# Prologue, first projection unit: the PE matmuls run as two column halves, each with its own wait on the layer-norm blocks

A Trainium2 kernel in raw Bass, reviewed for correctness before it was run.

## The reference

~~~python
import numpy as np
import jax
import jax.numpy as jnp
def _softmax(x, axis=-1):
    return jax.nn.softmax(x, axis=axis)
def _gelu(x):
    return jax.nn.gelu(x, approximate=True)
def _silu(x):
    return jax.nn.silu(x)
def _sigmoid(x):
    return jax.nn.sigmoid(x)
def _layernorm(x, axis=-1, eps=1e-05):
    m = jnp.mean(x, axis=axis, keepdims=True)
    v = jnp.var(x, axis=axis, keepdims=True)
    return (x - m) / jnp.sqrt(v + eps)
def _scatter_add(tgt, idx, src, axis=0):
    return tgt.at[idx].add(src)
def _segment_sum(src, seg, n):
    return jax.ops.segment_sum(src, seg, n)
kernel_name = 'mk_recurrent_d1_jaxref_r8_1c3a9b'
def setup_inputs(seed: int=0):
    np.random.seed(seed)
    _w = jnp.asarray
    def _L0_attn_setup():
        import jax, jax.numpy as jnp
        import numpy as np
        B, S, EMB = (2, 256, 512)
        NHEADS, KVHEADS, HEAD_D = (32, 8, 128)
        SPLITS = (NHEADS * HEAD_D, KVHEADS * HEAD_D, KVHEADS * HEAD_D)
        key = jax.random.key(seed)
        k1, k2, k3 = jax.random.split(key, 3)
        q = jax.random.normal(k1, (B, S, EMB), dtype=jnp.float32)
        w_qkv = jax.random.normal(k2, (sum(SPLITS), EMB), dtype=jnp.float32) * 0.02
        w_dense = jax.random.normal(k3, (EMB, NHEADS * HEAD_D), dtype=jnp.float32) * 0.02
        return {'q': q, 'w_qkv': w_qkv, 'w_dense': w_dense}
    _L0_attn_in = _L0_attn_setup()
    def _L0_ffn_setup():
        import jax, jax.numpy as jnp
        import numpy as np
        import math
        D = 512
        TOKENS = (4, 256)
        P = 0.8
        def conn_dense(kernel, x):
            w = jnp.where(kernel, jnp.asarray(1.0, x.dtype), jnp.asarray(-1.0, x.dtype))
            return x @ w
        def ei_dense(x, kernel, scale, p):
            in_dim = x.shape[-1]
            ne = round(in_dim * p)
            x_exc = x[..., :ne]
            x_inh = x[..., ne:]
            xx = jnp.concatenate([x_exc, -p / (1.0 - p) * x_inh], axis=-1)
            return scale * conn_dense(kernel, xx)
        key = jax.random.key(seed)
        ks = jax.random.split(key, 4)
        x = jax.random.normal(ks[0], (*TOKENS, D), dtype=jnp.float32)
        k0 = jax.random.bernoulli(ks[1], 0.5, (D, D))
        k1 = jax.random.bernoulli(ks[2], 0.5, (D, D))
        k2 = jax.random.bernoulli(ks[3], 0.5, (D, D))
        s = jnp.asarray(1.0 / math.sqrt(D), dtype=jnp.float32)
        return {'x': x, 'k0': k0, 's0': s, 'k1': k1, 's1': s, 'k2': k2, 's2': s}
    _L0_ffn_in = _L0_ffn_setup()
    _d = {'L0_attn_q': _L0_attn_in['q'], 'L0_attn_w_qkv': _L0_attn_in['w_qkv'], 'L0_attn_w_dense': _L0_attn_in['w_dense'], 'L0_ffn_k0': _L0_ffn_in['k0'], 'L0_ffn_s0': _L0_ffn_in['s0'], 'L0_ffn_k1': _L0_ffn_in['k1'], 'L0_ffn_s1': _L0_ffn_in['s1'], 'L0_ffn_k2': _L0_ffn_in['k2'], 'L0_ffn_s2': _L0_ffn_in['s2']}
    _x0 = _d['L0_attn_q']
    _d['L0_attn_q'] = jax.random.normal(jax.random.fold_in(jax.random.key(seed), 1), (1, 1024, 512), dtype=_x0.dtype)
    del _x0
    return _d
def reference(L0_attn_q, L0_attn_w_qkv, L0_attn_w_dense, L0_ffn_k0, L0_ffn_s0, L0_ffn_k1, L0_ffn_s1, L0_ffn_k2, L0_ffn_s2):
    def _L0_attn_ref(q, w_qkv, w_dense):
        import jax, jax.numpy as jnp
        import numpy as np
        B, S, EMB = (2, 256, 512)
        NHEADS, KVHEADS, HEAD_D = (32, 8, 128)
        SPLITS = (NHEADS * HEAD_D, KVHEADS * HEAD_D, KVHEADS * HEAD_D)
        Bq, Sq, _ = q.shape
        qkv = q @ w_qkv.T
        qs, ks, vs = jnp.split(qkv, np.cumsum(SPLITS)[:-1], axis=-1)
        G = NHEADS // KVHEADS
        qh = qs.reshape(Bq, Sq, KVHEADS, G, HEAD_D)
        kh = ks.reshape(Bq, Sq, KVHEADS, HEAD_D)
        vh = vs.reshape(Bq, Sq, KVHEADS, HEAD_D)
        scale = 1.0 / jnp.sqrt(jnp.float32(HEAD_D))
        scores = jnp.einsum('bskgd,btkd->bkgst', qh, kh) * scale
        causal = jnp.tril(jnp.ones((Sq, Sq), dtype=bool))
        scores = jnp.where(causal, scores, jnp.finfo(scores.dtype).min)
        probs = jax.nn.softmax(scores, axis=-1)
        attn = jnp.einsum('bkgst,btkd->bskgd', probs, vh)
        attn = attn.reshape(Bq, Sq, NHEADS * HEAD_D)
        return attn @ w_dense.T
    def _L0_ffn_ref(x, k0, s0, k1, s1, k2, s2):
        import jax, jax.numpy as jnp
        import numpy as np
        import math
        D = 512
        TOKENS = (4, 256)
        P = 0.8
        def conn_dense(kernel, x):
            w = jnp.where(kernel, jnp.asarray(1.0, x.dtype), jnp.asarray(-1.0, x.dtype))
            return x @ w
        def ei_dense(x, kernel, scale, p):
            in_dim = x.shape[-1]
            ne = round(in_dim * p)
            x_exc = x[..., :ne]
            x_inh = x[..., ne:]
            xx = jnp.concatenate([x_exc, -p / (1.0 - p) * x_inh], axis=-1)
            return scale * conn_dense(kernel, xx)
        h = s0 * conn_dense(k0, x)
        h = jax.nn.relu(h) * 2.0
        h = ei_dense(h, k1, s1, P)
        h = jax.nn.relu(h) * 2.0
        return ei_dense(h, k2, s2, P)
    x = L0_attn_q
    xn = _layernorm(x, axis=-1)
    s = _L0_attn_ref(xn, L0_attn_w_qkv, L0_attn_w_dense)
    g = _silu(_L0_ffn_ref(xn, L0_ffn_k0, L0_ffn_s0, L0_ffn_k1, L0_ffn_s1, L0_ffn_k2, L0_ffn_s2))
    x = x + s * g
    return x
_drawn_inputs = setup_inputs
def setup_inputs(seed=0):
    import zlib
    import numpy as np
    out = dict(_drawn_inputs(seed))
    spreads = {}
    factors = {}
    for name, (base, spread) in spreads.items():
        noise = np.random.default_rng([zlib.crc32(name.encode()), seed]).standard_normal(out[name].shape)
        drawn = base * np.exp(spread * noise) if base else spread * noise
        out[name] = jnp.asarray(drawn.astype(out[name].dtype))
    for name, factor in factors.items():
        out[name] = (out[name] * factor).astype(out[name].dtype)
    return out
~~~

## The kernel before

This version passed the check below.

Parts that the change does not touch are left out, as marked.

~~~python
from contextlib import ExitStack
import concourse.bass as bass
from concourse import mybir
F32 = mybir.dt.float32
F32R = mybir.dt.float32r
BF16 = mybir.dt.bfloat16
U8 = mybir.dt.uint8
ACT = mybir.ActivationFunctionType
ALU = mybir.AluOpType
P = 128
S, E = 1024, 512
GROUPS, HEADS = 8, 4
BLOCKS = S // P
CHUNKS = E // P
HALF = S // 2
EPS = 1e-5
SCALE = float(P) ** -0.5
CONSTS = 9
WARM_UP = 36
MASKED = -1e37
BIG = 3e38
EXC = round(E * 0.8)
INH_FACTOR = -0.8 / (1.0 - 0.8)
RAW = 5
TURN_RING = 2
PT_RING = 4
ATTN_RING = 2
SILU_RING = 6
STAT_RING = 8
PIECES = ["q0", "q1", "q2", "q3", "v", "k"]
PRO_PIECES = len(PIECES)
BODY_PIECES = HEADS + PRO_PIECES
def tri(i):
    return i * (i + 1) // 2
TURNS = tri(BLOCKS)
SCORES = HEADS * BLOCKS
BUSY = 1e9
PASS, SHORT_PASS, SIGNAL = 0.216, 0.109, 0.21
# ... lines 39 to 63 left out
def whole(item):
    return item[:-1] if item[0] in ("unit", "dense", "hidden") else item
def plan(kind, leads):
    queues = pe_queues(kind)
# ... lines 68 to 81 left out
    def chain(at_time, steps, then):
        engine, name, duration = steps[0]
        rest = steps[1:]
        task(at_time, engine, name, duration,
             (lambda e: chain(e, rest, then)) if rest else (lambda e: then(e + SIGNAL)))
    def advance(until):
        while tasks:
# ... lines 89 to 96 left out
    def row(b):
        if ("dense", b) in there and ("final", b) in there and b not in rows:
            rows.append(b)
            last_row = b == BLOCKS - 1
            chain(max(there[("dense", b)], there[("final", b)]) - SIGNAL, [("dve", ("gate", b), 0.6)],
                  lambda e: (there.update({("gated", b): e}), chain(
                      e - SIGNAL, [("dve", ("add_x", b), 0.6) if last_row else
                                   ("pool", ("add_x", b), 1.22)], ended.append)))
    def free_bank(*names):
        return lambda e: bank.update({n: e for n in names})
    def ready(item):
        what = item[0]
        if what == "scores":
            i, h = item[1:]
            half = i // 4
            if i == 0 and h and ("dense", BLOCKS - 2, HEADS - 1) not in end:
                return None
            if i in (0, 4):
# ... lines 115 to 117 left out
            if ("turn", (i - 2) % BLOCKS, (i - 2) % BLOCKS) not in end \
                    and i != 1:
                return None
            return max([bank.get(("score", b), 0.0) for b in score_banks(i, h)]
                       + [there[("unit", p, half)] for p in ("k", f"q{h}") if i in (0, 4)])
        if what == "turn":
            i, j = item[1:]
            if i and ("norm", i, HEADS - 1) not in there:
                return None
            n = tri(i) + j
            if n >= PT_RING and ("weigh", *pairs[n - PT_RING]) not in end:
                return None
            return max(bank.get(("turn", n % 2), 0.0), there.get(("norm", i, HEADS - 1), 0.0))
        if what == "weigh":
            i, j = item[1:]
            if item not in there or ((i, j) == (4, 4) and ("vblocks", 1) not in there):
                return None
            if i == j and i >= ATTN_RING and ("dense", i - ATTN_RING, HEADS - 1) not in end:
                return None
            return max(there[item], bank.get("attn", 0.0) if j == 0 else 0.0,
                       there[("vblocks", 1)] if (i, j) == (4, 4) else 0.0)
        if what == "final":
            b = item[1]
            needs = [("hidden", 1, b // 4, CHUNKS - 1), ("hidden", 0, 1, CHUNKS - 1), ("built", 2)]
            if ("scores", BLOCKS - 1, HEADS - 1) not in end \
                    or ("vblocks", 1) not in end \
                    or (b >= SILU_RING and ("gated", b - SILU_RING) not in there) \
                    or any(n not in there for n in needs):
                return None
            return max([bank.get(("score", b % 4), 0.0)] + [there[n] for n in needs])
        if open_item is not None:
            return 0.0 if open_item == whole(item) else None
        needs = []
        if what == "dense":
            if kind == "body" and item[1] == BLOCKS - 2 \
                    and ("weigh", BLOCKS - 1, BLOCKS - 1) not in end:
                return None
            needs = [("attn", item[1])] + ([("split", f"wd{HEADS - 1}")] if item[1] == 0 else [])
        elif what == "vblocks":
            needs = [("unit", "v", item[1])]
            if item[1] == 0 and ("weigh", BLOCKS - 1, 3) not in end:
                return None
        elif what == "unit" and item[2] == 0:
            needs = [("split", item[1])]
            if ("scores", 7 if item[1] == "k" else 3, HEADS - 1) not in end:
                return None
        elif what == "hidden":
            _, layer, half, o, c = item
            needs = [("built", layer)]
            if layer == 0 and ("scores", 4 * half + 3, HEADS - 1) not in end:
                return None
            if layer == 1:
# ... lines 170 to 173 left out
    pairs = [(i, j) for i in range(BLOCKS) for j in range(i + 1)]
    splits = [f"wd{n}" for n in range(HEADS)] + ([] if kind == "last" else PIECES)
    last_split = -9.0
    while any(at[q] < len(queue) for q, queue in enumerate(queues)):
        advance(t)
        if splits and t - last_split > 2.0:
            piece = splits[0]
            if piece.startswith("wd") \
# ... lines 182 to 186 left out
        choice = [(q, ready(queue[at[q]])) for q, queue in enumerate(queues) if at[q] < len(queue)]
        now = [(done[q] / total[q] - leads[q], q) for q, r in choice if r is not None and r <= t]
        if not now:
            t += 0.04
# ... lines 191 to 209 left out
        elif what == "turn":
# ... lines 211 to 215 left out
            chain(t, [("act", ("hi", item), 0.48), ("dve", ("lo", item), 0.61)], turn_split_at)
        elif what == "weigh" and item[1] == item[2]:
            bank["attn"] = BUSY
            chain(t, [("act", ("hi", item), 0.48), ("dve", ("lo", item), 0.61)],
# ... lines 220 to 226 left out
        elif what in ("unit", "dense", "hidden", "vblocks"):
            open_item = whole(item) if what != "vblocks" and item[-1] < CHUNKS - 1 else None
            if open_item is None:
                w = whole(item)
                steps = [("act", ("hi", w), 0.48)] if has_hi(w) else []
                steps += [("dve", ("lo", w), 0.61)]
                bank["shared"] = BUSY
                if what == "hidden":
                    chain(t, steps, lambda e, w=w: (bank.update({"shared": e}), chain(
                        e, [("pool", ("low", w), 1.25)], lambda e2, w=w: there.update({w: e2}))))
                else:
                    chain(t, steps, lambda e, w=w: (bank.update({"shared": e}), there.update({w: e}),
                                                    row(w[1]) if kind == "last" else None))
                if kind == "last" and w == ("unit", "v", 1):
                    for layer in range(3):
                        chain(t, [("dve", ("build", layer), 2.2)],
# ... lines 243 to 248 left out
def score_banks(i, h):
    return [h] if (i + 1) * P <= E else [2 * (h % 2), 2 * (h % 2) + 1]
def has_hi(item):
    return item[0] in ("vblocks", "hidden") or (item[0] == "unit" and item[1] != "v")
def score_exps(i, h):
    n = HEADS * i + h
# ... lines 255 to 258 left out
    return n - back + 1
def prologue():
    unit = lambda piece: [("unit", piece, 0, c) for c in range(CHUNKS)]
    ln = lambda *blocks: [("ln", b) for b in blocks]
# ... lines 263 to 281 left out
ORDERS = {"prologue": prologue(),
          "body": plan("body", (-0.12, -0.22, -0.38, 0.04, -0.44, 0))[1],
          "last": plan("last", (-1.29, -0.41, -1.57, 0.54, 0.76, -0.26, -0.81))[1]}
ROWS = [i[1] for i in ORDERS["last"]["dve"] if i[0] == "gate"]
def shared(kind):
    return [whole(i) for i in ORDERS[kind]["pe"]
            if i[0] == "vblocks" or (i[0] in ("unit", "dense", "hidden") and i[-1] == CHUNKS - 1)]
PRO_SHARED, BODY_SHARED = len(shared("prologue")), len(shared("body"))
PRO_HI = sum(map(has_hi, shared("prologue")))
BODY_HI = sum(map(has_hi, shared("body")))
class Run:
    def __init__(self, kind, g, engine):
        pro = kind == "prologue"
        self.kind, self.g, self.items = kind, g, ORDERS[kind][engine]
        self.shared0 = 0 if pro else PRO_SHARED + BODY_SHARED * g
        self.hi0 = 0 if pro else PRO_HI + BODY_HI * g
        self.piece0 = 0 if pro else PRO_PIECES + BODY_PIECES * g
        self.order = shared(kind)
        self.his = [i for i in self.order if has_hi(i)]
        self.splits = [i[1][1] for i in ORDERS[kind]["act"] if i[0] == "hi" and i[1][0] == "split"]
    def bank_free(self, no):
        return no - 2 if self.kind == "prologue" else no - 1
    def shared_no(self, item):
        return self.shared0 + self.order.index(item) + 1
# ... lines 306 to 309 left out
    def score_no(self, i, h):
        return SCORES * (self.g + 1 if i == 0 else self.g) + HEADS * i + h + 1
    def raw_slot(self, piece):
        n = self.splits.index(piece)
        return (n if self.kind == "prologue" else PRO_PIECES + n) % RAW
    def raw_turn(self, piece):
        n = self.splits.index(piece)
        return n // RAW + 1 if self.kind == "prologue" else \
            (PRO_PIECES + n) // RAW + 1 + BODY_PIECES // RAW * self.g
LOAD_X_BEFORE = {0: (0, 1, 2, 3), 2: (4, 5), 3: (6, 7)}
K_PIECE = PRO_PIECES + BODY_PIECES * (GROUPS - 1) + HEADS
HIDDEN = [w for w in shared("last") if w[0] == "hidden"]
def build(nc, x_d, wqkv_d, wd_d, k_ds, s_ds, out_d):
    assert BODY_PIECES % RAW == 0
    assert TURNS % TURN_RING == 0 and TURNS % PT_RING == 0
    ctx = ExitStack()
    with ctx:
        def sb(name, shape, dt=F32):
            return ctx.enter_context(nc.sbuf_tensor(name, shape, dt))
        def ps(name, shape):
            return ctx.enter_context(nc.psum_tensor(name, shape, F32))
        def sem(name):
            return ctx.enter_context(nc.semaphore(name))
        xn_hi = sb("xn_hi", [P, CHUNKS, S], F32R)
        xn_lo = sb("xn_lo", [P, CHUNKS, S], F32R)
        y = sb("y", [P, BLOCKS, E])
        raw = sb("raw", [P, RAW, E])
        w_hi = sb("w_hi", [P, PRO_PIECES, CHUNKS, P], F32R)
        w_lo = sb("w_lo", [P, PRO_PIECES, CHUNKS, P], F32R)
        wd_hi = sb("wd_hi", [P, HEADS, E], F32R)
        wd_lo = sb("wd_lo", [P, HEADS, E], F32R)
# ... lines 341 to 374 left out
        H_SLOTS = [(K_PIECE - n) % RAW for n in (2, 1)]
        H_RING = len(H_SLOTS)
        w_rows = [w[:, :, :, :].rearrange("p n c d -> p n (c d)") for w in (w_hi, w_lo)]
        ffn_w = [[w_rows[0][:, c, :] for c in range(CHUNKS)], [w_rows[1][:, c, :] for c in range(CHUNKS)],
                 [w_rows[c // 2][:, CHUNKS + c % 2, :] for c in range(CHUNKS)]]
        silu = [vt[:, 0:E], vt[:, E:2 * E]] \
            + [raw[:, slot, :] for slot in ((K_PIECE + 1) % RAW, (K_PIECE + 2) % RAW, *H_SLOTS)]
        ffn_in = ((xn_hi, xn_lo), (q_hi, q_lo), (xn_hi, xn_lo))
        BANKS4 = 4
        ps_s = ps("ps_s", [P, BANKS4 * E])
# ... lines 385 to 393 left out
        def shared_bank(run, item):
            if run.kind == "prologue" and item in run.order and run.order.index(item) % 2:
                return ps_o
            return ps_m
# ... lines 398 to 407 left out
        ln_hi = sem("ln_hi")
        ln_lo = sem("ln_lo")
        xn_ready = sem("xn_ready")
        w_hi_done = sem("w_hi_done")
# ... lines 412 to 435 left out
        LN_STEPS = 6
        block = ctx.enter_context(nc.Block())
        @block.sync
        def _(sp):
# ... lines 440 to 442 left out
            def load(kind, g):
                run = Run(kind, g, "act")
                for n, piece in enumerate(run.splits):
                    if kind == "prologue" and n in LOAD_X_BEFORE:
                        load_x(*LOAD_X_BEFORE[n])
                    if kind != "prologue" or n >= RAW:
                        sp.wait_ge(w_split, run.piece0 + n + 1 - RAW)
                    if piece.startswith("wd"):
                        src = wd_d[bass.ds(g, 1), int(piece[2]), :, :]
                    else:
                        src = wqkv_d[bass.ds(g + 1, 1), PIECES.index(piece), :, :]
                    slot = run.raw_slot(piece)
                    sp.dma_start(raw[:, slot, :], src.rearrange("a p e -> (a p) e"))\
                      .then_inc(raw_loaded[slot], 16)
            load("prologue", -1)
            for n, s_d in enumerate(s_ds):
                sp.dma_start(scales[:, n:n + 1], s_d.partition_broadcast(P)).then_inc(scales_loaded, 16)
# ... lines 460 to 473 left out
            for n, b in enumerate(ROWS):
                if b == BLOCKS - 1:
                    sp.wait_ge(last_row_ready, 1)
                else:
                    sp.wait_ge(row_ready, n + 1)
                sp.dma_start(out_d[b * P:(b + 1) * P, :], y[:, b, :]).then_inc(stored, 16)
            sp.wait_ge(stored, 16 * BLOCKS)
        @block.gpsimd
        def _(pool):
# ... lines 483 to 497 left out
            def run(kind, g):
                r = Run(kind, g, "pool")
                for what, *item in r.items:
# ... lines 501 to 508 left out
                    elif what == "lo":
                        piece = item[0][1]
                        pool.wait_ge(w_hi_done, r.piece_no(piece))
                        hi, lo = (w[:, PIECES.index(piece), :, :].rearrange("p c d -> p (c d)")
                                  for w in (w_hi, w_lo))
                        pool.tensor_tensor(lo, raw[:, r.raw_slot(piece), :], hi, ALU.subtract)\
                            .then_inc(w_split, 1)
# ... lines 516 to 523 left out
                    elif what == "low":
                        _, layer, half, o = item[0]
                        hi, lo = ffn_in[layer + 1]
                        cols = slice(half * HALF, (half + 1) * HALF)
                        u = HIDDEN.index(item[0])
                        pool.wait_ge(shared_read, r.shared_no(item[0]))
                        pool.tensor_tensor(lo[:, o, cols], raw[:, H_SLOTS[u % H_RING], :],
                                           hi[:, o, cols], ALU.subtract).then_inc(hidden_lo, 1)
            run("prologue", -1)
            with pool.Fori(0, GROUPS - 1) as g:
                run("body", g)
            run("last", GROUPS - 1)
        @block.scalar
        def _(act):
            def run(kind, g):
                r = Run(kind, g, "act")
                for what, *item in r.items:
# ... lines 541 to 557 left out
                    if what == "root":
                        half = slice(item[0] * 4, item[0] * 4 + 4)
                        act.wait_ge(ln_step, LN_STEPS * item[0] + 1)
                        act.activation(std[:, half], var_eps[:, half], ACT.Sqrt).then_inc(ln_sqrt, 1)
# ... lines 562 to 565 left out
                    if name == "ln":
                        b = item[1]
                        act.wait_ge(ln_turned, b + 1)
                        act.activation(xn_hi[:, :, b * P:(b + 1) * P],
                                       banks4[:, b % BANKS4, :].rearrange("p (c t) -> p c t", t=P),
                                       ACT.Copy).then_inc(ln_hi, 1)
# ... lines 572 to 583 left out
                    elif name == "unit":
                        _, piece, half = item
                        cols = slice(half * HALF, (half + 1) * HALF)
                        act.wait_ge(shared_done, r.shared_no(item))
                        if piece == "k":
                            act.activation(k_hi[:, cols], bank[:, :], ACT.Copy).then_inc(shared_hi, 1)
                        else:
                            act.activation(q_hi[:, int(piece[1]), cols], bank[:, :], ACT.Copy,
                                           scale=SCALE).then_inc(shared_hi, 1)
                    elif name == "vblocks":
# ... lines 594 to 598 left out
                    elif name == "hidden":
                        _, layer, half, o = item
                        act.wait_ge(shared_done, r.shared_no(item))
                        act.activation(ffn_in[layer + 1][0][:, o, half * HALF:(half + 1) * HALF],
                                       bank[:, :], ACT.Relu, scale=scales_x2[:, layer:layer + 1])\
                            .then_inc(shared_hi, 1)
                    elif name == "split":
# ... lines 606 to 608 left out
                        if piece.startswith("wd"):
                            act.wait_ge(shared_done, r.shared0)
                            dst = wd_hi[:, int(piece[2]), :]
                        else:
                            if kind != "prologue":
                                act.wait_ge(shared_done, r.shared_no(("unit", piece, 1)))
                            dst = w_hi[:, PIECES.index(piece), :, :].rearrange("p c d -> p (c d)")
                        act.activation(dst, raw[:, slot, :], ACT.Copy).then_inc(w_hi_done, 1)
            run("prologue", -1)
            with act.Fori(0, GROUPS - 1) as g:
                run("body", g)
# ... lines 620 to 622 left out
        def _(dve):
            dve.memset(credit[:, 0:1], 0.0).then_inc(turn_split, TURN_RING)
            dve.memset(credit[:, 1:2], 0.0).then_inc(attn_split, 1)
            def moments(half):
                blocks = slice(half * 4, half * 4 + 4)
                base = LN_STEPS * half
                for b in range(BLOCKS)[blocks]:
# ... lines 630 to 649 left out
            def run(kind, g):
                r = Run(kind, g, "dve")
                for what, *item in r.items:
# ... lines 653 to 713 left out
                    if name == "ln":
                        b = item[1]
                        dve.wait_ge(ln_hi, b + 1)
                        dve.tensor_tensor(xn_lo[:, :, b * P:(b + 1) * P],
                                          banks4[:, b % BANKS4, :].rearrange("p (c t) -> p c t", t=P),
                                          xn_hi[:, :, b * P:(b + 1) * P], ALU.subtract)\
                            .then_inc(ln_lo, 1)
                    elif name == "turn":
                        _, i, j = item
# ... lines 723 to 726 left out
                            .then_inc(turn_split, 1)
                    elif name == "weigh":
                        i = item[1]
                        dve.wait_ge(attn_hi, BLOCKS * g + i + 1)
                        dve.tensor_tensor(at_lo[:, i % ATTN_RING, :, :],
                                          ps_o[:, :].rearrange("p (h t) -> p h t", t=P),
                                          at_hi[:, i % ATTN_RING, :, :], ALU.subtract)\
                            .then_inc(attn_split, 1)
                    elif name == "unit":
                        _, piece, half = item
                        cols = slice(half * HALF, (half + 1) * HALF)
                        if piece == "v":
                            dve.wait_ge(shared_done, r.shared_no(item))
                            dve.tensor_copy(vt[:, cols], bank[:, :]).then_inc(shared_read, 1)
                            continue
                        dve.wait_ge(shared_hi, r.hi_no(item))
                        if piece == "k":
                            dve.tensor_tensor(k_lo[:, cols], bank[:, :], k_hi[:, cols],
                                              ALU.subtract).then_inc(shared_read, 1)
                        else:
                            h = int(piece[1])
                            dve.scalar_tensor_tensor(out=q_lo[:, h, cols], in0=bank[:, :],
                                                     scalar=SCALE, in1=q_hi[:, h, cols],
                                                     op0=ALU.mult, op1=ALU.subtract)\
                                .then_inc(shared_read, 1)
                    elif name == "vblocks":
                        half = item[1]
                        dve.wait_ge(shared_hi, r.hi_no(item))
                        dve.tensor_tensor(v_lo[:, half * 4:half * 4 + 4, :],
                                          bank[:, :].rearrange("p (b d) -> p b d", d=P),
                                          v_hi[:, half * 4:half * 4 + 4, :], ALU.subtract)\
                            .then_inc(shared_read, 1)
                    elif name == "dense":
                        i = item[1]
                        dve.wait_ge(shared_done, r.shared_no(item))
                        dve.wait_ge(shared_read, r.shared_no(item) - 1)
                        dve.tensor_tensor(y[:, i, :], bank[:, :], y[:, i, :], ALU.add)\
                            .then_inc(shared_read, 1)
                    elif name == "hidden":
                        _, layer, half, o = item
                        u = HIDDEN.index(item)
                        dve.wait_ge(shared_hi, r.hi_no(item))
                        if u >= H_RING:
                            dve.wait_ge(hidden_lo, u + 1 - H_RING)
                        dve.tensor_scalar(raw[:, H_SLOTS[u % H_RING], :], bank[:, :],
                                          scales_x2[:, layer:layer + 1], 0.0, ALU.mult, ALU.max)\
                            .then_inc(shared_read, 1)
                    elif name == "split":
                        piece = item[1]
                        slot = r.raw_slot(piece)
                        dve.wait_ge(w_hi_done, r.piece_no(piece))
                        if piece.startswith("wd"):
                            hi, lo = (w[:, int(piece[2]), :] for w in (wd_hi, wd_lo))
                        else:
                            hi, lo = (w[:, PIECES.index(piece), :, :].rearrange("p c d -> p (c d)")
                                      for w in (w_hi, w_lo))
                        dve.tensor_tensor(lo, raw[:, slot, :], hi, ALU.subtract).then_inc(w_split, 1)
            def build_ffn_weights(layer):
                slot = (K_PIECE + layer) % RAW
                bits = raw[:, slot, :].bitcast(U8).rearrange("p (c o) -> p c o", o=E)
                dve.wait_ge(raw_loaded[slot], 16 * ((K_PIECE + layer) // RAW + 1))
                for c in range(CHUNKS):
                    scaled_part = layer > 0 and c == CHUNKS - 1
                    mul, add = (inh_mul[:, 0:1], inh_add[:, 0:1]) if scaled_part else (2.0, -1.0)
                    dve.tensor_scalar(ffn_w[layer][c], bits[:, c, :], mul, add,
                                      ALU.mult, ALU.add).then_inc(ffn_w_built, 1)
            run("prologue", -1)
            dve.wait_ge(w_split, PRO_PIECES)
            dve.wait_ge(consts, CONSTS)
            with dve.Fori(0, GROUPS - 1) as g:
                run("body", g)
            run("last", GROUPS - 1)
        @block.tensor
        def _(pe):
            def three(out, sta, mov, start, stop):
                (sta_hi, sta_lo), (mov_hi, mov_lo) = sta, mov
                pe.matmul(out, sta_hi, mov_hi, start=start, stop=False)
                pe.matmul(out, sta_hi, mov_lo, start=False, stop=False)
                return pe.matmul(out, sta_lo, mov_hi, start=False, stop=stop)
            pe.wait_ge(consts, 5)
            for _ in range(WARM_UP):
                pe.transpose(ps_t[0][:, 0, :], ident[:, :], ident[:, :])
            def run(kind, g):
                r = Run(kind, g, "pe")
                for item in r.items:
                    name = item[0]
                    bank = shared_bank(r, whole(item))
                    if name == "ln":
                        b = item[1]
                        pe.wait_ge(xn_ready, b + 1)
                        if b >= BANKS4:
                            pe.wait_ge(ln_lo, b + 1 - BANKS4)
                        for c in range(CHUNKS):
                            mm = pe.transpose(banks4[:, b % BANKS4, c * P:(c + 1) * P],
                                              x_sb[:, b, c * P:(c + 1) * P], ident[:, :])
                        mm.then_inc(ln_turned, 1)
                    elif name == "scores":
                        _, i, h = item
                        if kind == "prologue" and h == 0:
                            pe.wait_ge(ln_lo, BLOCKS)
                        if i in (0, 4):
                            pe.wait_ge(shared_read, r.shared0 + 1 + max(
                                r.order.index(("unit", p, i // 4)) for p in (f"q{h}", "k")))
                        if kind != "prologue":
                            pe.wait_ge(exp_done, r.score_no(i, h) - 1 - (HEADS * i + h)
                                       + score_exps(i, h))
                        rows = slice(i * P, (i + 1) * P)
                        banks = score_banks(i, h)
                        width = (i + 1) * P // len(banks)
                        for n, score_bank in enumerate(banks):
                            cols = slice(n * width, (n + 1) * width)
                            mm = three(banks4[:, score_bank, 0:width], (q_hi[:, h, rows], q_lo[:, h, rows]),
                                       (k_hi[:, cols], k_lo[:, cols]), True, True)
                        mm.then_inc(scores_done, 1)
                    elif name == "turn":
                        _, i, j = item
                        t = tri(i) + j
                        pe.wait_ge(turn_split, TURNS * g + t + 1)
                        if j == 0:
                            pe.wait_ge(normed, SCORES * g + HEADS * (i + 1))
                        for h in range(HEADS):
                            mm = pe.transpose(ps_t[t % TURN_RING][:, h, :],
                                              probs[i % 2][:, h, j * P:(j + 1) * P], ident[:, :])
                        mm.then_inc(turned, 1)
                    elif name == "weigh":
                        _, i, j = item
                        t = tri(i) + j
                        if (i, j) == (0, 0):
                            pe.wait_ge(shared_read, r.shared0)
                        if (i, j) == (4, 4):
                            pe.wait_ge(shared_read, r.shared_no(("vblocks", 1)))
                        if j == 0:
                            pe.wait_ge(attn_split, BLOCKS * g + i + 1)
                        pe.wait_ge(turn_split, TURNS * g + t + 1 + TURN_RING)
                        mm = three(ps_o[:, :], (v_hi[:, j, :], v_lo[:, j, :]),
                                   tuple(pt[:, t % PT_RING, :, :].rearrange("p h t -> p (h t)")
                                         for pt in (pt_hi, pt_lo)), j == 0, j == i)
                        if j == i:
                            mm.then_inc(weighed, 1)
                    elif name == "unit":
                        _, piece, half, c = item
                        no = r.shared_no(whole(item))
                        if c == 0:
                            if kind != "prologue" or no > 2:
                                pe.wait_ge(shared_read, r.bank_free(no))
                            elif no == 1:
                                pe.wait_ge(ln_lo, BLOCKS // 2)
                            if half == 0:
                                pe.wait_ge(w_split, r.piece_no(piece))
                        cols = slice(half * HALF, (half + 1) * HALF)
                        w = PIECES.index(piece)
                        mm = three(bank[:, :], (w_hi[:, w, c, :], w_lo[:, w, c, :]),
                                   (xn_hi[:, c, cols], xn_lo[:, c, cols]), c == 0, c == CHUNKS - 1)
                        if c == CHUNKS - 1:
                            mm.then_inc(shared_done, 1)
                    elif name == "vblocks":
                        half = item[1]
                        pe.wait_ge(shared_read, r.shared_no(item) - 1)
                        for n in range(4):
                            b = half * 4 + n
                            mm = pe.transpose(bank[:, n * P:(n + 1) * P], vt[:, b * P:(b + 1) * P],
                                              ident[:, :])
                        mm.then_inc(shared_done, 1)
                    elif name == "dense":
                        _, i, h = item
                        if h == 0:
                            pe.wait_ge(shared_read, r.shared_no(whole(item)) - 1)
                            pe.wait_ge(attn_split, BLOCKS * g + i + 2)
                            if i == 0:
                                pe.wait_ge(w_split, r.piece_no(f"wd{HEADS - 1}"))
                        mm = three(bank[:, :], (at_hi[:, i % ATTN_RING, h, :],
                                                at_lo[:, i % ATTN_RING, h, :]),
                                   (wd_hi[:, h, :], wd_lo[:, h, :]), h == 0, h == HEADS - 1)
                        if h == HEADS - 1:
                            mm.then_inc(shared_done, 1)
                    elif name == "final":
                        b = item[1]
                        if b == 0:
                            pe.wait_ge(ffn_w_built, CHUNKS * 3)
                            pe.wait_ge(exp_done, SCORES * GROUPS)
                        if b >= BANKS4:
                            pe.wait_ge(silu_done, b - BANKS4 + 1)
                        if b % 4 == 0:
                            pe.wait_ge(hidden_lo, HIDDEN.index(("hidden", 1, b // 4, CHUNKS - 1)) + 1)
                        for c in range(CHUNKS):
                            for part in (0, 1):
                                mm = pe.matmul(banks4[:, b % BANKS4, :],
                                               ffn_in[2][part][:, c, b * P:(b + 1) * P], ffn_w[2][c],
                                               start=(c == 0 and part == 0),
                                               stop=(c == CHUNKS - 1 and part == 1))
                        mm.then_inc(final_done, 1)
                    elif name == "hidden":
                        _, layer, half, o, c = item
                        if c == 0:
                            pe.wait_ge(shared_read, r.shared_no(whole(item)) - 1)
                            pe.wait_ge(ffn_w_built, CHUNKS * (layer + 1))
                            if layer:
                                pe.wait_ge(hidden_lo, HIDDEN.index(("hidden", 0, half, CHUNKS - 1)) + 1)
                        cols = slice(half * HALF, (half + 1) * HALF)
                        for part in (0, 1):
                            mm = pe.matmul(bank[:, :], ffn_w[layer][c][:, o * P:(o + 1) * P],
                                           ffn_in[layer][part][:, c, cols],
                                           start=(c == 0 and part == 0),
                                           stop=(c == CHUNKS - 1 and part == 1))
                        if c == CHUNKS - 1:
                            mm.then_inc(shared_done, 1)
            run("prologue", -1)
            with pe.Fori(0, GROUPS - 1) as g:
                run("body", g)
            run("last", GROUPS - 1)
def kernel(**inputs):
    import numpy as np
    import concourse.bacc as bacc
    from concourse.bass_utils import run_bass_kernel_spmd
    x = np.ascontiguousarray(inputs["L0_attn_q"]).reshape(S, E)
    w = np.asarray(inputs["L0_attn_w_qkv"])
    wq = w[:GROUPS * HEADS * P].reshape(GROUPS, HEADS, P, CHUNKS, P)
    wk = w[GROUPS * HEADS * P:][:GROUPS * P].reshape(GROUPS, 1, P, CHUNKS, P)
    wv = w[(GROUPS * HEADS + GROUPS) * P:].reshape(GROUPS, 1, P, CHUNKS, P)
    wqkv = np.ascontiguousarray(np.concatenate([wq, wv, wk], 1).transpose(0, 1, 4, 3, 2))
    wqkv = wqkv.reshape(GROUPS, PRO_PIECES, P, E)
    wd = np.ascontiguousarray(np.asarray(inputs["L0_attn_w_dense"]).T).reshape(GROUPS, HEADS, P, E)
    arrays = {"x": x, "wqkv": wqkv, "wd": wd}
    for n in range(3):
        arrays[f"k{n}"] = np.ascontiguousarray(inputs[f"L0_ffn_k{n}"])
        arrays[f"s{n}"] = np.asarray(inputs[f"L0_ffn_s{n}"]).reshape(1)
    nc = bacc.Bacc("TRN2", target_bir_lowering=False, num_devices=1)
    ap = {name: nc.dram_tensor(name, a.shape, mybir.dt.from_np(a.dtype), kind="ExternalInput").ap()
          for name, a in arrays.items()}
    out = nc.dram_tensor("out", (S, E), F32, kind="ExternalOutput").ap()
    build(nc, ap["x"], ap["wqkv"], ap["wd"], [ap[f"k{n}"] for n in range(3)],
          [ap[f"s{n}"] for n in range(3)], out)
    result = run_bass_kernel_spmd(nc, [arrays], core_ids=[0]).results[0]["out"]
    return result.reshape(1, S, E)
~~~

## The change

The first projection unit of the prologue used to wait until four layer-normed token blocks had been split into hi and lo parts. It now runs as two 256-column accumulation groups in the same PSUM bank. The first group starts once two blocks are ready and the second once four are, so PE work overlaps the tail of the layer norm. The later chunk items of that unit issue nothing except the final `shared_done` signal, and all other units keep their path.

~~~diff
--- before.py
+++ after.py
@@ -868,16 +868,23 @@
                         no = r.shared_no(whole(item))
                         if c == 0:
                             if kind != "prologue" or no > 2:
                                 pe.wait_ge(shared_read, r.bank_free(no))
-                            elif no == 1:
-                                pe.wait_ge(ln_lo, BLOCKS // 2)
                             if half == 0:
                                 pe.wait_ge(w_split, r.piece_no(piece))
-                        cols = slice(half * HALF, (half + 1) * HALF)
                         w = PIECES.index(piece)
-                        mm = three(bank[:, :], (w_hi[:, w, c, :], w_lo[:, w, c, :]),
-                                   (xn_hi[:, c, cols], xn_lo[:, c, cols]), c == 0, c == CHUNKS - 1)
+                        if kind == "prologue" and no == 1:
+                            for cols in (slice(0, HALF // 2), slice(HALF // 2, HALF)) if c == 0 else ():
+                                pe.wait_ge(ln_lo, cols.stop // P)
+                                for n in range(CHUNKS):
+                                    mm = three(bank[:, cols], (w_hi[:, w, n, :], w_lo[:, w, n, :]),
+                                               (xn_hi[:, n, cols], xn_lo[:, n, cols]),
+                                               n == 0, n == CHUNKS - 1)
+                        else:
+                            cols = slice(half * HALF, (half + 1) * HALF)
+                            mm = three(bank[:, :], (w_hi[:, w, c, :], w_lo[:, w, c, :]),
+                                       (xn_hi[:, c, cols], xn_lo[:, c, cols]),
+                                       c == 0, c == CHUNKS - 1)
                         if c == CHUNKS - 1:
                             mm.then_inc(shared_done, 1)
                     elif name == "vblocks":
                         half = item[1]
~~~

## The check

The check is the build for the chip, then a run in the instruction-level simulator with its race detector on. The run must end, and the outputs must be finite and agree with the reference within bounds. The ways it can end:

A. it passes
B. a data race: two accesses to the same memory (SBUF, PSUM or DRAM) that nothing orders, a PSUM bank conflict among them
C. a semaphore race: a wait that different increments can meet, or an increment or clear that is not ordered with a wait and can change what the wait sees
D. deadlock or hang: instructions wait on each other for ever, whether the build finds the cycle, the simulator stops, or the run times out
E. NaN or inf turns up in an output or on the way
F. wrong values: finite, but they differ from the reference by more than the check allows
G. a read of memory that was never written or still holds another tile's data, or an access out of bounds
H. the build refuses the kernel: no space, an operand or instruction that the hardware rules do not allow, or a check of the builder such as low-precision accumulation
I. the chip stops the program with an error

## The review, before the run

**What actually moves.** Only twelve matmuls can run earlier: the first half's four chunks times three products. They read `xn_hi`/`xn_lo` columns 0:256 and one piece of `w_hi`/`w_lo`, and they write `bank[:, 0:256]`. Everything downstream hangs on `shared_done`, whose increment still comes after `ln_lo >= 4`.

**xn_hi / xn_lo.** ACT writes `xn_hi` block b and increments `ln_hi`. DVE waits `ln_hi >= b + 1`, writes `xn_lo` block b and increments `ln_lo`. With `cols.stop // P` the waits are 256/128 = 2 and 512/128 = 4. Count 2 covers blocks 0 and 1, which are columns 0:256; count 4 covers columns 0:512. Block order is the one already assumed by `pe.wait_ge(ln_lo, b + 1 - BANKS4)`.

While the first half runs, ACT and DVE may write blocks 2 and 3. Those columns are disjoint from 0:256 in every chunk. The old kernel already read columns 0:512 while blocks 4 to 7 could be written through the same strided pattern, so the detector has accepted this form of overlap.

**Weights.** `pe.wait_ge(w_split, r.piece_no(piece))` still precedes the matmuls, because the first unit has `half == 0`. It now comes before the `ln_lo` waits. PE is in order and no decrement of either semaphore is shown, so the swap matters only if `ln_lo >= 4` had been resolving an ambiguous `w_split` count. DVE's `wait_ge(w_split, PRO_PIECES)` after its prologue suggests that Pool does the prologue splits, which gives one incrementing engine. The omitted order lists leave a small doubt.

**PSUM bank.** `order.index(item)` is 0, so the bank is `ps_m`. No earlier user is visible: warm-up uses `ps_t[0]` and the layer norm uses `banks4`. ACT reads `ps_m` only after `shared_done >= 1`, so no reader can collide with the second group.

**Accumulation bits.** The second group's `n == 0` start clears the written bits of the whole bank. The Trainium skill's PSUM page says this clears bits and not data. The first group has already issued its last matmul with stop set, so nothing accumulates into 0:256 afterwards. The groups are sequential, not interleaved. The `ln`, `turn` and `vblocks` transposes already pack four separate writes into one bank.

**Signal.** At c = 1, 2, 3 the loop runs over `()`, so `mm` keeps its earlier value. At c = 3 `mm.then_inc(shared_done, 1)` attaches to the last matmul of the second half if the four items are adjacent, as `unit = lambda piece: [...]` produces them. Had an `ln` item been placed between them, `mm.then_inc(shared_done, 1)` would be called on a later PE transpose. Matmuls complete in program order, so that transpose completes after the unit, but it already carries the `ln_turned` increment. With the four items adjacent there is exactly one `shared_done` increment for the unit.

**Deadlock.** The old code also required `ln_lo >= 4` at c == 0, so `ln` items 0 to 3 already precede it on PE. No new dependency is added. Unit 2 has no `ln_lo` wait of its own and is still covered by PE order.

**Shapes and Python.** `(a, b) if c == 0 else ()` parses as a conditional iterable. Both sides have 256 columns. The output starts at byte 0 or 1024 and stays inside one bank. The weight index `n` and the xn chunk index `n` agree. `kind == "prologue"` short-circuits before `no`, which can depend on a loop register, is compared.

**Numerics.** Each output column sees the same twelve products in the same order as before: chunk 0 to 3, hi·hi, hi·lo, lo·hi. The second half does not touch the first half's sums, so the values should be identical.

**Least trusted place.** The reused `mm` at c = 3 deserves the least trust, since its correctness rests on the omitted prologue order. Next is the reordered `w_split` wait.

A 91%, B 2%, C 2%, D 1%, E 0.5%, F 1.5%, G 0.5%, H 1%, I 0.5%.

Forecast: A

## The result

The version passed the check.

## Why

The two column halves are two accumulation groups in one PSUM bank, run one after the other. `for cols in (slice(0, HALF // 2), slice(HALF // 2, HALF)) if c == 0 else ()` is the outer loop and `for n in range(CHUNKS)` the inner one. The first half therefore issues its twelve matmuls, the last with stop set, before the second half's `n == 0` start.

The Trainium skill's page "PSUM — Partial Sum Buffer" says a start clears the written bits of the whole 2 KiB bank in the written quadrants and leaves the data. Columns 0:256 are finished by then, so the cleared bits cost nothing.

With the loops swapped, chunk outside and half inside, the second half's start would clear the first half's bits after chunk 0. On a chip the first half's chunk 1 would then overwrite, and columns 0:256 would lose chunk 0: finite, wrong values (not run).

The early reads are covered by `pe.wait_ge(ln_lo, cols.stop // P)`, which gives 256 // 128 = 2 and 512 // 128 = 4. DVE increments `ln_lo` once per block, after `dve.wait_ge(ln_hi, b + 1)`, and the waits on `b + 1` assume that the blocks come in order, so each count vouches for both `xn_hi` and `xn_lo` of the blocks read. While the first half runs, blocks 2 and 3 may still be written, in columns 256:512, which it does not read. Had the wait used `cols.start // P`, the counts would be 0 and 2, and neither wait would cover the blocks its half reads (not run).

The weights stay behind `pe.wait_ge(w_split, r.piece_no(piece))`, since `half == 0` holds for this unit. The order of the two waits changed. Both still have to be met before the unit can finish, and no instruction stands between them that another engine needs, so the swap adds no cycle. The old code already asked for four blocks at the same point of the PE stream.

The result is read only after `shared_done`. ACT waits for it directly. DVE waits for it directly for a `v` piece, and otherwise through `shared_hi`.

The increment is still issued once, under `if c == CHUNKS - 1`. At c = 1, 2 and 3 the loop runs over an empty tuple, so `mm` is still the last matmul of the second half, provided the unit's four items are adjacent. The `unit` lambda builds them that way. One increment after each half would have raised the count by two for this unit and let ACT or DVE read while the second half was being written (not run).

Each output column receives the same twelve products in the same order as before, so the sums should not change.

The evidence is one pass, with no run of a variant. It does not show how much time was saved, or whether the simulator's schedule ever had the first half overlap the writes of blocks 2 and 3. The prologue's item order is among the lines left out, so the adjacency of the four items rests on the lambda alone.

## On a chip

The simulator follows the written-bits, and the skill's PSUM page reports a whole-bank clear of bits, not data, as measured on trn2, so the two sequential groups should behave alike on a chip. Whether the earlier start shortens the prologue there is not settled by anything shown.

## The review in hindsight

The forecast was right. The deciding step was the one under "Accumulation bits": "The first group has already issued its last matmul with stop set, so nothing accumulates into 0:256 afterwards." It read the loop nesting rather than only noting that two groups share a bank, an arrangement that, nested the other way, could have given silent wrong sums on a chip. The counts 2 and 4 were worked out from `cols.stop // P`, and the deadlock question was closed by noting that the old code had the same four-block requirement at the same point.

One small gap is real. The bank's readers were given as "ACT reads `ps_m` only after `shared_done >= 1`", but DVE reads it as well. Its waits, `dve.wait_ge(shared_done, r.shared_no(item))` for `v` and `dve.wait_ge(shared_hi, r.hi_no(item))` otherwise, close that case too, so the conclusion stands. The doubt about `mm` at the last chunk was fairly kept, since the order list that would settle it is left out.

## What to carry to other kernels

When one matmul output is split into column groups within a PSUM bank, check the loop nesting: each group must finish all its accumulation before the next group's start, because a start clears the written bits of the whole bank in the quadrants it writes. When a wait is split to let work begin earlier, compute each new count from the end of the range that is read, check that the producer signals its parts in that order, and check that the completion signal is still raised once, on the last instruction of the last part.
